# A change to a kernel

A Trainium2 kernel in raw Bass. Each change is traced through the code before it is run; then its result is given, and at the end why.

## The inputs

From the reference program:

~~~python
kernel_name = 'mk_hybrid_d1_jaxref_r8_6d8276'
~~~

The reference program's inputs, by name, type and shape:

~~~text
L0_attn_a_x: float32 [4, 1024, 256]
L0_attn_a_W_rvk: float32 [768, 256]
L0_attn_a_W_out: float32 [256, 256]
L0_attn_a_time_decay: float32 [256]
L0_attn_a_time_first: float32 [256]
L0_attn_b_wq: float32 [256, 256]
L0_attn_b_bq: float32 [256]
L0_attn_b_wk: float32 [256, 256]
L0_attn_b_bk: float32 [256]
L0_attn_b_wv: float32 [256, 256]
L0_attn_b_bv: float32 [256]
L0_attn_b_wg: float32 [256, 256]
L0_attn_b_bg: float32 [256]
L0_attn_b_wo: float32 [256, 256]
L0_attn_b_bo: float32 [256]
L0_attn_b_gn_w: float32 [256]
L0_attn_b_gn_b: float32 [256]
L0_attn_b_gamma: float32 [16]
L0_ffn_router_w: float32 [256, 64]
L0_ffn_router_bias: float32 [64]
L0_ffn_wg: float32 [64, 256, 64]
L0_ffn_wu: float32 [64, 256, 64]
L0_ffn_wd: float32 [64, 64, 256]
L0_ffn_swg: float32 [2, 256, 256]
L0_ffn_swu: float32 [2, 256, 256]
L0_ffn_swd: float32 [2, 256, 256]
~~~

## The kernel

This version passes the check below. Parts that the changes do not touch are left out, as marked.

~~~python
from contextlib import ExitStack
import concourse.bass as bass
from concourse import mybir
P = 128
F32 = mybir.dt.float32
BF16 = mybir.dt.bfloat16
I32 = mybir.dt.int32
U32 = mybir.dt.uint32
ALU = mybir.AluOpType
ACT = mybir.ActivationFunctionType
AX_X = mybir.AxisListType.X
EPS = 1e-5
class Arena:
    def __init__(self, tensor, floats):
        self.tensor, self.floats, self.at = tensor, floats, 0
    def take(self, *shape, at=None):
        n = 1
        for s in shape:
            n *= s
        start = self.at if at is None else at
        assert start + n <= self.floats, (start, n, self.floats)
        if at is None:
            self.at += n
        piece = self.tensor[:, start:start + n]
        if len(shape) == 2:
            piece = piece.rearrange("p (a b) -> p a b", a=shape[0])
        if len(shape) == 3:
            piece = piece.rearrange("p (a b c) -> p a b c", a=shape[0], b=shape[1])
        if len(shape) == 4:
            piece = piece.rearrange("p (a b c d) -> p a b c d", a=shape[0], b=shape[1], c=shape[2])
        return piece
class Sems:
    def __init__(self, nc, ctx, phase):
        self.nc, self.phase, self.known = nc, phase, {}
        ctx.callback(self.release)
    def __call__(self, name):
        if name not in self.known:
            self.known[name] = self.nc.alloc_semaphore(name=f"{self.phase}_{name}")
# ... lines 39 to 42 left out
class Chain:
    def __init__(self, engine, sem, per_turn=0, turn=0, before=0):
        self.engine, self.sem, self.n = engine, sem, 0
        self.base = per_turn * turn + before
# ... lines 47 to 54 left out
def one_tile(ap, t):
    names = " ".join("abc"[:len(ap.shape) - 2])
    return ap[(slice(None), bass.ds(t, 1)) + (slice(None),) * (len(ap.shape) - 2)].rearrange(
        f"p o {names} -> p (o {names.split()[0]}) {' '.join(names.split()[1:])}")
def time_mix(nc, k, x, w_rvk, w_out, time_decay, time_first):
    B, T, C = x.shape
    TB = T // P
    CH = C // P
    N = 512
# ... lines 64 to 66 left out
    RING = 4
    R_MIN = 36.0
    assert T == 2 * N and CH == 2 and BLK == 4 and 2 * C == N
    arena = k.arena
    arena.at = 0
# ... lines 72 to 87 left out
    delta = arena.take(RING, N)
    wa = arena.take(RING, N)
    wb = arena.take(RING, N)
    a2 = arena.take(RING, N)
    b2 = arena.take(RING, N)
    er = arena.take(RING, N)
    vs = arena.take(RING, N)
    num = arena.take(RING, N)
# ... lines 96 to 100 left out
    with ExitStack() as ctx:
        sem = Sems(nc, ctx, "mix")
        rkv = [[ctx.enter_context(nc.psum_tensor(f"mix_{g}{c}", [P, N], F32)) for g in "kvr"] for c in range(2)]
        banks = [ctx.enter_context(nc.psum_tensor(f"mix_{g}", [P, N], F32)) for g in ("tp", "op")]
        block = ctx.enter_context(nc.Block())
        @block.sync
        def _(sp):
# ... lines 108 to 114 left out
        def _(act):
# ... lines 116 to 124 left out
            def copy_transposes(g):
                for c in range(CH):
                    act.wait_ge(sem("tp_full"), CH * g + c + 1)
                    act.activation(xnt[:, g % 2, c, :], banks[c][:, :], ACT.Copy).then_inc(sem("tp_read"), 1)
            def exps(n):
                c, i = place(n)[2], n % RING
                _, pv, pr = rkv[n % 2]
# ... lines 132 to 135 left out
                steps.step(act.activation(vs[:, i, :], pv[:, :], ACT.Copy))
# ... lines 137 to 147 left out
            def invert(n):
                i = n % RING
# ... lines 150 to 163 left out
        def _(pe):
            pe.wait_ge(k.const_ready, k.CONSTS)
            def transposes(g):
                for c in range(CH):
# ... lines 168 to 171 left out
                    for j in range(BLK):
                        if c == 0:
                            pe.wait_ge(sem("xn_ready"), BLK * g + j + 1)
                        last = pe.transpose(banks[c][:, j * P:(j + 1) * P], xn[:, g % 2, j, c * P:(c + 1) * P], k.ident[:, :])
                    last.then_inc(sem("tp_full"), 1)
            def project(n):
# ... lines 178 to 181 left out
                for which, bank in zip((2, 1, 0), rkv[n % 2]):
                    at = which * C + c * P
                    for half in range(CH):
                        last = pe.matmul(bank[:, :], wrvk[:, half, at:at + P], xnt[:, g % 2, half, :],
                                         start=half == 0, stop=half == CH - 1)
                last.then_inc(sem("rkv_ready"), 1)
            def output(g):
                pe.wait_ge(sem("y_ready"), CH * (g + 1))
                for i, bank in enumerate(banks):
# ... lines 191 to 193 left out
                    for j in range(2):
                        at = (2 * i + j) * P
                        for half in range(CH):
                            last = pe.matmul(bank[:, j * C:(j + 1) * C], yt[:, g % 2, half, at:at + P], wout[:, half, :],
                                             start=half == 0, stop=half == CH - 1)
                    last.then_inc(sem("op_full"), 1)
# ... lines 200 to 212 left out
        def _(pool):
# ... lines 214 to 219 left out
            def sums(n):
                b, h, c = place(n)
                i, before = n % RING, slice(h * N, (h + 1) * N)
                pool.wait_ge(sem("pq_ready"), n + 1)
                pool.wait_ge(sem("exp1"), n + 1)
                pool.tensor_tensor(num[:, i, :], wa[:, i, :], p[:, b % 2, c, before], ALU.mult)
                steps.step(pool.tensor_tensor(wa[:, i, :], wa[:, i, :], q[:, b % 2, c, before], ALU.mult))
                steps.step(pool.tensor_tensor(vs[:, i, :], wb[:, i, :], vs[:, i, :], ALU.mult))
# ... lines 228 to 231 left out
                pool.tensor_tensor(wa[:, i, :], wa[:, i, :], er[:, i, :], ALU.mult).then_inc(sem("sums_ready"), 1)
# ... lines 233 to 239 left out
        def _(dve):
            dve.memset(r_min, R_MIN).then_inc(sem("setup"), 1)
            for c in range(CH):
                dve.memset(o[:, c, 0:1], -1e38).then_inc(sem("setup"), 1)
                for turn in range(2):
                    dve.memset(p[:, turn, c, 0:1], 0.0).then_inc(sem("setup"), 1)
                    dve.memset(q[:, turn, c, 0:1], 0.0).then_inc(sem("setup"), 1)
            SETUP = 1 + 5 * CH
            steps = Chain(dve, sem("steps"))
            def leads():
# ... lines 250 to 252 left out
                steps.step(dve.tensor_scalar(fall, decay, -1.0, None, ALU.mult))
                steps.link(dve.tensor_tensor(lead, first, decay, ALU.subtract))
                steps.link(dve.tensor_scalar(minus_lead, lead, -1.0, None, ALU.mult))
# ... lines 256 to 265 left out
            def normalise(g):
# ... lines 267 to 269 left out
                for j in range(BLK):
                    dve.tensor_scalar(xn[:, g % 2, j, :], k.res[:, BLK * g + j, :], moments[:, g, j, 0:1],
                                      rstd[:, g, j:j + 1], ALU.subtract, ALU.mult).then_inc(sem("xn_ready"), 1)
            def differences(n):
                _, h, c = place(n)
                before, after = slice(h * N, (h + 1) * N), slice(h * N + 1, (h + 1) * N + 1)
# ... lines 276 to 279 left out
                dve.scalar_tensor_tensor(delta[:, n % RING, :], pk[:, :], decay[:, c:c + 1], o[:, c, before],
                                         ALU.add, ALU.subtract).then_inc(sem("delta_ready"), 1)
            def states(n):
                b, h, c = place(n)
                i, after, start = n % RING, slice(h * N + 1, (h + 1) * N + 1), slice(h * N, h * N + 1)
                dve.wait_ge(sem("exp2"), n + 1)
                steps.step(dve.tensor_tensor(bv2, b2[:, i, :], vs[:, i, :], ALU.mult))
                steps.step(dve.tensor_tensor_scan(q[:, b % 2, c, after], a2[:, i, :], b2[:, i, :], q[:, b % 2, c, start],
                                                  ALU.mult, ALU.add))
                dve.wait_ge(sem("steps"), steps.n - 1)
                steps.link(dve.tensor_tensor_scan(p[:, b % 2, c, after], a2[:, i, :], bv2, p[:, b % 2, c, start],
                                                  ALU.mult, ALU.add))
                dve.sem_inc(sem("pq_ready"), 1)
            def outputs(n):
                dve.wait_ge(sem("inverse"), n + 1)
                dve.tensor_tensor(yt[:, n // CH % 2, n % CH, :], num[:, n % RING, :], wa[:, n % RING, :], ALU.mult)\
# ... lines 296 to 323 left out
class Slots:
    NO_PAIR = 2.0
    TAIL = 4
    def __init__(self, nc, tokens, width, experts, choices):
# ... lines 328 to 332 left out
        self.expert = nc.dram_tensor("slots_expert", (self.tiles,), I32, kind="Internal").ap()
class Choices:
    def __init__(self, k, sem, ring):
        self.k, self.sem, self.ring = k, sem, ring
# ... lines 337 to 342 left out
    def add_pair(self, dve, pair, turn, place):
        k = self.k
        for i in range(self.K):
            for j in range(2):
                if i == 0:
                    dve.wait_ge(self.sem(f"in{place + j}"), 16 * turn + 16)
# ... lines 349 to 351 left out
                weight = k.gate[:, bass.ds(2 * pair + j, 1), i:i + 1].rearrange("p o i -> p (o i)")
                dve.scalar_tensor_tensor(tile, self.ring[:, place + j, i, :], weight, tile, ALU.mult, ALU.add)\
# ... lines 354 to 356 left out
def experts(nc, k, phase, zeroed, router_w, router_bias, w_gu, w_d, sw_gu, sw_d, out=None):
    NT, D = k.res.shape[1], k.res.shape[2]
    E = router_w.shape[1]
    F = w_d.shape[1]
    K = 4
    KH = D // P
    BLK = 4
    N = BLK * P
# ... lines 365 to 368 left out
    arena = k.arena
    arena.at = 0
# ... lines 371 to 373 left out
    wd = arena.take(E, D, at=0)
# ... lines 375 to 379 left out
    wgu = arena.take(KH, E, 2 * F)
    after_big = arena.at
    arena.at = big
    hot = [arena.take(NT * E // 2).bitcast(BF16).rearrange("p (t e) -> p t e", e=E) for _ in range(K)]
# ... lines 384 to 386 left out
    before = arena.take(E, NT)
# ... lines 388 to 397 left out
    tile_expert = arena.take(2)
    tile_expert_i = arena.take(2).bitcast(I32)
    passed = arena.take(2, E)
    assert arena.at <= after_big
    arena.at = after_big
    slot = arena.take(NT, K).bitcast(I32)
    pair = arena.take(NT, K).bitcast(I32)
    gate = k.gate
    expert_row = arena.take(NX).bitcast(I32)
    at_experts = arena.at
    logit = arena.take(NT, E)
    choice = arena.take(NT, 8)
    sgu = arena.take(KH, 2 * SH * P)
    sd = arena.take(SH, D)
    rw = arena.take(KH, E)
    bias = arena.take(BLK, E)
    stats = arena.take(BLK, 6)
    moments = arena.take(2, BLK, 2)
    rstd = arena.take(2, BLK)
    xs_at = arena.at
    xs = arena.take(2, BLK, D)
    xst_at = arena.at
    xst = arena.take(KH, N)
    biased = arena.take(BLK, E)
    row_max = arena.take(BLK)
    best = arena.take(BLK, 8)
    which = arena.take(BLK, 8).bitcast(U32)
    assert SH <= 2 * BLK * D // N
    sg = arena.take(2, N, at=xst_at)
    sht = arena.take(SH, N, at=xs_at)
    arena.at = at_experts
    XRING, YRING = 8, 4
    xin = arena.take(XRING, 2, W)
    goes_to = arena.take(XRING, 2).bitcast(I32)
    xt = arena.take(2, 2 * KH * P)
    weights = arena.take(2, 2, KH, 2 * F)
# ... lines 434 to 439 stand in the diff
    with ExitStack() as ctx:
        sem = Sems(nc, ctx, phase + "_route")
        tp = [ctx.enter_context(nc.psum_tensor(f"{phase}_tp{h}", [P, N], F32)) for h in range(KH)]
        lg = ctx.enter_context(nc.psum_tensor(f"{phase}_lg", [P, BLK, E], F32))
        ranks = ctx.enter_context(nc.psum_tensor(f"{phase}_ranks", [P, 2, BLK * E], F32))
        gate_ps = [ctx.enter_context(nc.psum_tensor(f"{phase}_gate{i}", [P, N], F32)) for i in range(2)]
        up_ps = [ctx.enter_context(nc.psum_tensor(f"{phase}_up{i}", [P, N], F32)) for i in range(2)]
        down_ps = [bank[:, :].rearrange("p (j d) -> p j d", d=D) for bank in tp]
        SUMS = K - 1
        block = ctx.enter_context(nc.Block())
        @block.sync
        def _(sp):
            sp.dma_start(rw, router_w.rearrange("(h p) n -> p h n", p=P)).then_inc(sem("rw"), 16)
            for j in range(BLK):
                sp.dma_start(bias[:, j, :], router_bias.rearrange("(o e) -> o e", o=1).to_broadcast([P, E]))\
                    .then_inc(sem("rw"), 16)
            sp.dma_start(sgu, sw_gu.rearrange("(h p) n -> p h n", p=P)).then_inc(sem("shared_w"), 16)
            sp.dma_start(sd, sw_d.rearrange("(j p) n -> p j n", p=P)).then_inc(sem("shared_w"), 16)
            sp.wait_ge(sem("tile_expert"), 1)
            sp.dma_start(slots.expert.rearrange("(p j) -> p j", j=2), tile_expert_i[0:NX // 2])\
                .then_inc(sem("expert_out"), 16)
            sp.wait_ge(sem("expert_out"), 16)
            sp.dma_start(expert_row[0:1], slots.expert.rearrange("(o n) -> o n", o=1)).then_inc(sem("expert_in"), 16)
            sp.wait_ge(sem("dispatched"), 1)
            sp.dma_start(wgu, w_gu.rearrange("(h p) e n -> p h e n", p=P)).then_inc(sem("wgu"), 16)
            def load_down(first, end):
                sp.dma_start(wd[0:F, first:end], w_d[first:end].rearrange("e f d -> f e d")).then_inc(sem("wd"), 16)
            sp.wait_ge(sem("scattered0"), 16 * K * NT // 2)
            load_down(0, WD_HALF)
            sp.wait_ge(sem("gu_full"), SH * (NB - 1))
            load_down(WD_XNT, WD_LAST)
            sp.wait_ge(sem("gu_full"), SH * NB)
            load_down(WD_LAST, E)
            sp.wait_ge(sem("scattered1"), 16 * K * NT // 2)
            load_down(WD_HALF, WD_XNT)
            sp.wait_ge(sem("expert_in"), 16)
            sp.wait_ge(sem("wgu"), 16)
            sp.wait_ge(sem("wd"), 4 * 16)
        @block.tensor
        def _(pe):
            pe.wait_ge(sem("rw"), 16 * (1 + BLK))
            def score(n, place):
                for h in range(KH):
                    pe.wait_ge(sem("tp_read"), KH * n + h + 1)
                    for j in range(BLK):
                        if h == 0:
                            pe.wait_ge(sem("xs_ready"), BLK * n + j + 1)
                        last = pe.transpose(tp[h][:, j * P:(j + 1) * P], xs[:, place, j, h * P:(h + 1) * P], k.ident[:, :])
                    last.then_inc(sem("tp_full"), 1)
                pe.wait_ge(sem("xst_ready"), KH * n + KH)
                pe.wait_ge(sem("lg_read"), n + 1)
                for j in range(BLK):
                    for h in range(KH):
                        last = pe.matmul(lg[:, j, :], xst[:, h, j * P:(j + 1) * P], rw[:, h, :],
                                         start=h == 0, stop=h == KH - 1)
                last.then_inc(sem("lg_full"), 1)
            def rank(n):
                pe.wait_ge(sem("sum_steps"), SUMS * (n + 1))
                pe.wait_ge(sem("counts_read"), 2 * n + 2)
                here = bass.ds(n * BLK * E, BLK * E)
# ... lines 500 to 502 left out
            def gate_up(n, j):
                pe.wait_ge(sem("sht_ready"), SH * n + j + 1)
                for bank, at in ((gate_ps[j % 2], j * P), (up_ps[j % 2], (SH + j) * P)):
                    for h in range(KH):
                        last = pe.matmul(bank[:, :], sgu[:, h, at:at + P], xnt[:, h, bass.ds(N * n, N)],
                                         start=h == 0, stop=h == KH - 1)
                last.then_inc(sem("gu_full"), 1)
            def down(n):
                for j, ms in ((0, range(SH - 1)), (2, range(SH - 1)), (0, [SH - 1]), (1, range(SH)),
# ... lines 512 to 515 left out
                    for m in ms:
                        last = pe.matmul(down_ps[j // 2][:, j % 2, :], sht[:, m, j * P:(j + 1) * P], sd[:, m, :],
                                         start=m == 0, stop=m == SH - 1, skip_group_check=True)
                    if j % 2 == 1:
                        last.then_inc(sem("down_full"), 1)
# ... lines 521 to 540 left out
        def _(act):
# ... lines 542 to 544 left out
            def transposed(n, place, is_first=False):
                if not is_first:
                    act.wait_ge(sem("lg_full"), n)
                for h in range(KH):
                    act.wait_ge(sem("tp_full"), KH * n + h + 1)
                    act.activation(xst[:, h, :], tp[h][:, :], ACT.Copy).then_inc(sem("xst_ready"), 1)
                    act.activation(xnt[:, h, bass.ds(N * n, N)], tp[h][:, :], ACT.Copy).then_inc(sem("tp_read"), 1)
                act.activation(xn[:, bass.ds(BLK * n, BLK), 0:D], xs[:, place], ACT.Copy).then_inc(sem("xn_kept"), 1)
            def exp(n):
                act.wait_ge(sem("shifted"), n + 1)
                tiles = logit[:, bass.ds(BLK * n, BLK), :]
                act.activation(tiles, tiles, ACT.Exp).then_inc(sem("exps"), 1)
            def keep_counts(n):
                tiles = bass.ds(BLK * n, BLK)
                act.wait_ge(sem("counted"), n + 1)
                act.sem_inc(sem("counts_come"), 1)
                act.activation(pos[:, tiles, :], ranks[:, 0, :].rearrange("p (t e) -> p t e", e=E), ACT.Copy)\
                    .then_inc(sem("counts_read"), 1)
                act.activation(count[:, :, tiles], ranks[:, 1, :].rearrange("p (t e) -> p e t", e=E), ACT.Copy)\
# ... lines 564 to 589 left out
        def _(pool):
# ... lines 591 to 597 left out
            def add_choices(n):
                steps = Chain(pool, sem("sum_steps"), SUMS, n)
                tiles = bass.ds(BLK * n, BLK)
# ... lines 601 to 619 left out
            pool.iota(pair, [[K * P, NT], [1, K]], base=0, channel_multiplier=K).then_inc(sem("pair"), 1)
            pool.memset(xn[:, :, D + 1:W], 0.0).then_inc(sem("pair"), 1)
            pool.wait_ge(sem("pair"), 2)
            pool.wait_ge(sem("xn_kept"), NB)
            HALF = NT // 2
            for i in range(K):
                pool.wait_ge(sem("slots_ready"), i + 1)
                for half in range(2):
                    if i:
                        pool.wait_ge(sem(f"scattered{half}"), 16 * HALF * i)
                    tiles = slice(half * HALF, (half + 1) * HALF)
# ... lines 631 to 633 left out
                    for t in range(half * HALF, (half + 1) * HALF):
                        pool.indirect_dma_start(out=slots.x, in_=xn[:, t, :], in_offset=None,
                                                out_offset=bass.IndirectOffsetOnAxis(ap=slot[:, t, i:i + 1], axis=0))\
# ... lines 637 to 640 left out
        def _(dve):
# ... lines 642 to 656 left out
            def normalise(n, place, xs_used=True):
# ... lines 658 to 662 left out
                for j in range(BLK):
                    dve.tensor_scalar(xs[:, place, j, :], one_tile(k.res, BLK * n + j), moments[:, place, j, 0:1],
                                      rstd[:, place, j:j + 1], ALU.subtract, ALU.mult).then_inc(sem("xs_ready"), 1)
            def choose(n):
                steps = Chain(dve, sem("top_steps"), 2 * BLK + 4, n)
                tiles = bass.ds(BLK * n, BLK)
# ... lines 669 to 690 left out
            def multiply(n, j):
                dve.wait_ge(sem("sg_ready"), SH * n + j + 1)
                dve.tensor_tensor(sht[:, j, :], sg[:, j % 2, :], up_ps[j % 2][:, :], ALU.mult)\
                    .then_inc(sem("sht_ready"), 1)
            def add_down(n):
                for j in range(2):
                    dve.wait_ge(sem("down_full"), 2 * n + j + 1)
                    tiles = k.res[:, bass.ds(BLK * n + 2 * j, 2), :]
# ... lines 699 to 724 left out
            c.link(dve.tensor_tensor_scan(before.rearrange("p e t -> p (e t)"), restart.rearrange("p e t -> p (e t)"),
                                          count.rearrange("p e t -> p (e t)"), 0.0, ALU.mult, ALU.add))
# ... lines 727 to 730 left out
            c.link(dve.tensor_tensor_scan(ends, restart[:, 0, 1:2].to_broadcast([P, E]), tiles_f, 0.0,
                                          ALU.mult, ALU.add))
            c.link(dve.tensor_tensor(base, ends, tiles_f, ALU.subtract))
            c.link(dve.tensor_scalar(base, base, float(P), None, ALU.mult))
# ... lines 735 to 738 left out
            for i in range(K):
                c.link(dve.tensor_tensor(picked, hot[i], pos, ALU.mult))
# ... lines 741 to 749 left out
                    multiply(1, 0)
                if i == 1:
                    multiply(1, 2)
                if i == 3:
                    add_down(1)
                    multiply(2, 0)
            dve.wait_ge(sem("tile_no"), 1)
            HALF = NX // 2
            c.link(dve.tensor_tensor(passed[0:HALF], tile_no[0:HALF].unsqueeze(2).to_broadcast([HALF, 2, E]),
                                     ends[0:HALF].unsqueeze(1).to_broadcast([HALF, 2, E]), ALU.is_ge))
            c.link(dve.tensor_reduce(tile_expert[0:HALF], passed[0:HALF], AX_X, ALU.add))
            c.link(dve.tensor_scalar(tile_expert_i[0:HALF], tile_expert[0:HALF], float(E - 1), None, ALU.min))
            dve.sem_inc(sem("tile_expert"), 1)
            dve.wait_ge(sem("exps"), NB)
            for i in range(K):
                if i < 2:
                    multiply(2, i + 1)
                c.link(dve.tensor_tensor(picked, hot[i], logit, ALU.mult))
                if i == 1:
                    multiply(2, 3)
                if i == 3:
                    multiply(3, 0)
                c.link(dve.tensor_reduce(gate[:, :, i], picked, AX_X, ALU.add))
                if i == 2:
                    add_down(2)
            multiply(3, 1)
            multiply(3, 2)
            c.link(dve.tensor_reduce(gate_sum, gate, AX_X, ALU.add))
            c.link(dve.reciprocal(gate_sum, gate_sum))
            multiply(3, 3)
            c.link(dve.tensor_tensor(gate, gate, gate_sum.unsqueeze(2).to_broadcast([P, NT, K]), ALU.mult))
            dve.sem_inc(sem("dispatched"), 1)
            add_down(3)
            with dve.Fori(4, NB) as n:
                for j in range(SH):
                    multiply(n, j)
                add_down(n)
# ... lines 787 to 794 stand in the diff
        LAG = 3
        assert NP % RING == 0
        block = ctx.enter_context(nc.Block())
        def all_steps(engine, step, lag):
            for s in range(RING):
                step(0, s, s)
            with engine.Fori(1, NP // RING) as g:
                for r in range(RING):
                    step(g, r, None)
            for s in range(NP, NP + lag):
                step(s // RING, s % RING, s)
        def pair_of(g, r, s, back):
            if s is not None and not 0 <= s - back < NP:
                return None
            turn = g if r >= back else g - 1
            place = (r - back) % RING
            return RING * turn + place, turn, place
        def load_experts(engine, held, g, pairs):
            row = expert_row[0:1, bass.ds(2 * (RING * g + pairs[0]), 2 * len(pairs))]
            _, values = nc.values_load_multi_w_load_instructions(
                row, engines=[engine], min_val=0, max_val=E - 1,
                skip_runtime_bounds_check_because="tile_expert is a count of experts, cut off at E - 1")
            for at, pair in enumerate(pairs):
                held[pair] = values[2 * at:2 * at + 2]
        @block.sync
        def _(sp):
            def step(g, r, s):
                n, _, place = pair_of(g, r, s, 0)
                if s is None:
                    sp.wait_ge(sem("xt_full"), n + 1 - XRING)
                    sp.wait_ge(sem("numbers_kept"), n + 1 - XRING)
                sp.dma_start(xin[:, place], x_v[bass.ds(n, 1)].rearrange("s p t d -> p (s t) d"))\
                    .then_inc(sem(f"x_in{place}"), 16)
            all_steps(sp, step, 0)
            for place in range(YRING):
                sp.wait_ge(sem(f"y_out{place}"), 32 * NP // YRING)
        @block.gpsimd
        def _(pool):
            for n in range(NP):
                pool.wait_ge(sem("numbers_kept"), n + 1)
                pool.wait_ge(sem("y_read"), 2 + n + 1)
                for j in range(2):
                    pool.indirect_dma_start(
                        out=slots.y, in_=ytile[:, n % YRING, j, :], in_offset=None, bounds_check=slots.pairs - 1,
                        oob_is_err=False, out_offset=bass.IndirectOffsetOnAxis(
                            ap=goes_to[:, n % XRING, j:j + 1], axis=0))\
# ... lines 841 to 852 stand in the diff
                    pe.wait_ge(sem(f"x_in{place}"), 16 * turn + 16)
                    pe.wait_ge(sem("xt_read"), n + 1)
                    for j in range(2):
                        for h in range(KH):
                            last = pe.transpose(xt_ps[place % 2][:, (j * KH + h) * P:(j * KH + h + 1) * P],
                                                xin[:, place, j, h * P:(h + 1) * P], k.ident[:, :])
                    last.then_inc(sem("xt_full"), 1)
                pair = pair_of(g, r, s, 1)
                if pair is not None:
                    n, turn, place = pair
                    pe.wait_ge(sem("weights_ready"), 2 * (n + 1))
                    pe.wait_ge(sem("xt_read"), 2 + n + 1)
                    pe.wait_ge(sem("ht_ready"), n + 1)
                    for j in range(2):
                        for h in range(KH):
                            last = pe.matmul(h_ps[place % 2][:, j * P:(j + 1) * P], weights[:, place % 2, j, h, :],
                                             xt[:, place % 2, (j * KH + h) * P:(j * KH + h + 1) * P],
                                             start=h == 0, stop=h == KH - 1)
                    last.then_inc(sem("h_full"), 1)
# ... lines 872 to 891 stand in the diff
                    act.wait_ge(sem("xt_full"), n + 1)
                    if s is None or s >= 2:
                        act.wait_ge(sem("h_full"), n - 1)
                    act.activation(xt[:, place % 2], xt_ps[place % 2][:, :], ACT.Copy).then_inc(sem("xt_read"), 1)
                pair = pair_of(g, r, s, 1)
                if pair is not None:
                    n, turn, place = pair
                    act.wait_ge(sem("h_full"), n + 1)
# ... lines 900 to 906 stand in the diff
            dve.sem_inc(sem("y_read"), 2)
            held = {}
            def step(g, r, s):
                if r in (0, RING // 2) and (s is None or s < NP):
                    load_experts(mybir.EngineType.DVE, held, g, range(r, r + RING // 2))
                pair = pair_of(g, r, s, 0)
                if pair is not None:
                    n, turn, place = pair
                    if s is None or s >= 2:
                        dve.wait_ge(sem("h_full"), n - 1)
                        dve.sem_inc(sem("weights_free"), 1)
                    for j in range(2):
                        dve.tensor_copy(weights[:, place % 2, j],
                                        wgu[:, :, bass.ds(held[r][j], 1), :].rearrange("p h o n -> p h (o n)"))\
                            .then_inc(sem("weights_ready"), 1)
                pair = pair_of(g, r, s, 1)
                if pair is not None:
                    n, turn, place = pair
                    dve.wait_ge(sem(f"x_in{place}"), 16 * turn + 16)
                    dve.tensor_copy(goes_to[:, place, :], xin[:, place, :, D].bitcast(I32)).then_inc(sem("numbers_kept"), 1)
# ... lines 927 to 941 stand in the diff
        return
    with ExitStack() as ctx:
        sem = Sems(nc, ctx, phase + "_sum")
        choices = Choices(k, sem, chosen_y)
        block = ctx.enter_context(nc.Block())
        @block.vector
        def _(dve):
            with dve.Fori(0, NT // G) as g:
                for pair in range(G // 2):
                    choices.add_pair(dve, G // 2 * g + pair, g, 2 * pair)
        @block.sync
        def _(sp):
            OUTS = NT // G
            view = out.rearrange("b (t p) c -> p (b t) c", p=P)
            for t in range(NT):
                choices.load(sp, t)
            for g in range(OUTS):
                tiles = slice(g * G, (g + 1) * G)
                sp.wait_ge(sem("added"), K * G * (g + 1))
                sp.dma_start(view[:, tiles, :], k.res[:, tiles, :]).then_inc(sem("stored"), 16)
            sp.wait_ge(sem("stored"), 16 * OUTS)
def retention(nc, k, w_qk, w_vg, w_o, b_q, b_k, b_vg, b_o, gn_w, gn_b, gamma, batches):
    B = batches
    NT, D = k.res.shape[1], k.res.shape[2]
    TB = NT // B
    HEADS = gamma.shape[0]
    DH = D // HEADS
    CH = D // P
    HC = HEADS // CH
    GR = 4
    BLK = 4
    N = BLK * P
    T = TB * P
    H = TB // BLK
    COUNT = float(T * DH)
    assert DH * 2 * GR == P and H == 2 and CH == 2
    arena = k.arena
    arena.at = 0
# ... lines 980 to 1010 left out
    update = arena.take(CH, P)
# ... lines 1012 to 1019 left out
    with ExitStack() as ctx:
        sem = Sems(nc, ctx, "ret")
        choices = Choices(k, sem, chosen_y)
        def bank(name):
            return ctx.enter_context(nc.psum_tensor(f"ret_{name}", [P, N], F32))
# ... lines 1025 to 1047 left out
        block = ctx.enter_context(nc.Block())
        @block.sync
        def _(sp):
            def rows(dst, src, width):
# ... lines 1052 to 1068 left out
            rows(bias_v, b_vg[0:D], D)
            rows(bias_o, b_o, D)
# ... lines 1071 to 1074 left out
            for c in range(CH):
                for par in range(2):
                    src = bass.AP(tensor=powers_dram.tensor, offset=(c * HC + par) * W + 1,
                                  ap=[[1, P], [2 * W, GR], [1, P]])
                    sp.dma_start(turned[:, :, c, par, :], src).then_inc(sem("decay"), 16)
                src = bass.AP(tensor=powers_dram.tensor, offset=c * HC * W + P + 1, ap=[[W, HC], [0, DH], [1, P]])
# ... lines 1081 to 1086 left out
        def _(pe):
            pe.wait_ge(sem("w"), 16 * LOADS)
            def transpose_x(b, h, first=False):
                pe.wait_ge(sem("tp_read"), tp_project(b, h, first) + 1)
                for c in range(CH):
                    for j in range(BLK):
                        if c == 0:
                            pe.wait_ge(sem("xn_ready"), TB * b + BLK * h + j + 1)
                        last = pe.transpose(tpx[c][:, j * P:(j + 1) * P], xn[:, BLK * h + j, c * P:(c + 1) * P],
                                            k.ident[:, :])
                    last.then_inc(sem("tp_full") if c == 0 else sem("tx_full"), 1)
            def project(b, h, uses):
                pe.wait_ge(sem("xnt_ready"), CH * (H * b + h + 1))
                for m in uses:
# ... lines 1101 to 1104 left out
                    if m < PJ_T:
                        weights = wqk[:, :, m * P:(m + 1) * P] if m < 2 * CH else wvg[:, :, D + (m - 2 * CH) * P:][:, :, 0:P]
                        for c in range(CH):
                            last = pe.matmul(pj[m % 2][:, :], weights[:, c], xnt[:, h, c, :], start=c == 0, stop=c == CH - 1)
                    else:
                        for i in range(2):
                            j = 2 * (m - PJ_T) + i
                            for c in range(CH):
                                last = pe.matmul(pj[m % 2][:, i * D:(i + 1) * D], xnt[:, h, c, j * P:(j + 1) * P],
                                                 wvg[:, c, 0:D], start=c == 0, stop=c == CH - 1)
                    last.then_inc(sem("pj_full"), 1)
            def chunks(b):
                def output_of(j):
# ... lines 1118 to 1123 left out
                    for c in range(CH):
                        cols = slice(c * P, (c + 1) * P)
                        pe.matmul(bank[:, cols], state[:, j % 2, c, :], qst[:, c, j * P:(j + 1) * P],
                                  start=True, stop=False, skip_group_check=True)
                        for g in range(GR):
                            for par in range(2):
                                last = pe.matmul(bank[32 * g:32 * (g + 1), cols],
# ... lines 1131 to 1133 left out
                    last.then_inc(sem("rt_full"), 1)
# ... lines 1135 to 1137 left out
                for j in range(TB):
                    here = slice(j * P, (j + 1) * P)
                    pe.wait_ge(sem("tp_read"), tp_chunks(b) + j + 1)
                    for c in range(CH):
                        last = pe.transpose(tp[:, c * P:(c + 1) * P], kt[:, c, here], k.ident[:, :])
                    last.then_inc(sem("tp_full"), 1)
                    for c in range(CH):
                        for g in range(GR):
                            if c == 0:
                                pe.wait_ge(sem("sc_read"), GR * (TB * b + j) + g + 1)
                            rows = slice(2 * DH * g, 2 * DH * (g + 1))
                            last = pe.matmul(sc[g][:, 2 * c * P:2 * (c + 1) * P].rearrange("p (q n) -> p q n", q=2),
                                             kt[rows, c, here], qm[rows, c, :, here], start=True, stop=True)
                            if c == CH - 1:
                                last.then_inc(sem("sc_full"), 1)
                    if j:
                        output_of(j - 1)
                    if j < TB - 1:
                        pe.wait_ge(sem("up_read"), UP_TURN * b + j + 1)
                        pe.wait_ge(sem("kd_ready"), TB * b + j + 1)
                        for c in range(CH):
                            v_of_half = values[:, j, GR * c:GR * (c + 1), :].rearrange("p g (s d) -> p g s d", d=DH)[:, :, 0:3:2, :]
                            last = pe.matmul(up[:, c * P:(c + 1) * P], kd[:, j % 2, c * P:(c + 1) * P],
                                             v_of_half, start=True, stop=True)
                        last.then_inc(sem("up_full"), 1)
# ... lines 1163 to 1167 left out
            def output(b):
                for i in range(TB // 2):
# ... lines 1170 to 1172 left out
                    for j in range(2):
                        for c in range(CH):
                            at = (2 * i + j) * P
                            last = pe.matmul(outs[i % 2][:, j * D:(j + 1) * D], ret[:, c, at:at + P], wo[:, c, :],
                                             start=c == 0, stop=c == CH - 1)
                    last.then_inc(sem("rt_full"), 1)
# ... lines 1179 to 1203 left out
        def _(act):
            act.preload_act_table(ACT.Silu)
            act.wait_ge(sem("w"), 16 * LOADS)
            def copy_xt(b, h, first=False):
                act.wait_ge(sem("tp_full"), tp_project(b, h, first) + 1)
                act.activation(xnt[:, h, 0, :], tpx[0][:, :], ACT.Copy).then_inc(sem("tp_read"), 1)
                act.wait_ge(sem("tx_full"), H * b + h + 1)
                act.activation(xnt[:, h, 1, :], tpx[1][:, :], ACT.Copy).then_inc(sem("tx_read"), 1)
# ... lines 1212 to 1214 left out
            def add_bias(b, h, uses):
                for m in uses:
# ... lines 1217 to 1225 left out
                    else:
                        act.activation(gates[:, m % CH, bass.ds(T * b + h * N, N)], pj[m % 2][:, :], ACT.Silu, bias=bias)\
                            .then_inc(sem("pjt_read"), 1)
            def chunks(b):
                for j in range(TB):
                    act.wait_ge(sem("rt_full"), RT_TURN * b + j + 1)
                    act.activation(ret[:, :, j * P:(j + 1) * P], rts[j % 2][:, 0:D].rearrange("p (c n) -> p c n", c=CH), ACT.Copy)\
# ... lines 1233 to 1244 left out
            for g in range(GR):
                act.wait_ge(sem("decay_turned"), g + 1)
                act.activation(decay[:, g].rearrange("p c q n -> p (c q n)"), sc[g][:, :], ACT.Copy)\
# ... lines 1248 to 1258 left out
        def _(pool):
# ... lines 1260 to 1277 left out
            def decay_q(b, h):
                pool.wait_ge(sem("pjt_read"), pjt_project(b, h) + CH)
                for c in range(CH):
                    q4 = qt[:, c, h * N:(h + 1) * N].rearrange("p (j n) -> p j n", n=P)
                    s4 = qst[:, c, h * N:(h + 1) * N].rearrange("p (j n) -> p j n", n=P)
                    pool.tensor_tensor(s4, q4, q_decay[:, c, :].unsqueeze(1).to_broadcast([P, BLK, P]), ALU.mult)\
                        .then_inc(sem("qst_ready"), 1)
            def add_output_bias(b):
                pool.wait_ge(sem("choices_added"), b + 1)
                tiles = k.res[:, bass.ds(TB * b, TB), :]
# ... lines 1288 to 1309 left out
        def _(dve):
# ... lines 1311 to 1327 left out
            def normalise(b, h):
                dve.wait_ge(sem("rstd_ready"), H * b + h + 1)
                for j in range(BLK):
                    t = BLK * h + j
                    dve.tensor_scalar(xn[:, t, :], one_tile(k.res, TB * b + t), moments[:, j, 0:1], rstd[:, j:j + 1],
                                      ALU.subtract, ALU.mult).then_inc(sem("xn_ready"), 1)
# ... lines 1334 to 1338 left out
            def keep_values(b, h):
                for m in range(PJ_T, PJ_USES):
                    dve.wait_ge(sem("pj_full"), pj_project(b, h) + m + 1)
                    for i in range(2):
                        t = BLK * h + 2 * (m - PJ_T) + i
                        place = values[:, t].rearrange("p g (s d) -> p g s d", d=DH)[:, :, 0:3:2, :]
                        last = dve.tensor_tensor(place, pj[m % 2][:, i * D:(i + 1) * D].rearrange("p (g s d) -> p g s d", s=2, d=DH),
                                                 bias_v.rearrange("p (g s d) -> p g s d", s=2, d=DH), ALU.add)
                    last.then_inc(sem("pjv_read"), 1)
            def chunk(b, j):
# ... lines 1349 to 1352 left out
                for c in range(CH):
                    last = dve.tensor_tensor(
                        kd[:, j % 2, c * P:(c + 1) * P].rearrange("p (g q d) -> p g q d", g=GR, q=2),
                        tp[:, c * P:(c + 1) * P].rearrange("p (g q d) -> p g q d", g=GR, q=2),
                        decay[:, :, c, :, P - 1:P].to_broadcast([P, GR, 2, DH]), ALU.mult)
                last.then_inc(sem("tp_read"), 1)
                dve.wait_ge(sem("tp_read"), 1 + tp_chunks(b) + j + 1)
                dve.sem_inc(sem("kd_ready"), 1)
                for g in range(GR):
                    dve.wait_ge(sem("sc_full"), GR * (TB * b + j) + g + 1)
                    dve.tensor_tensor(masked[:, j % 2, g, :], sc[g][:, :], decay[:, g].rearrange("p c q n -> p (c q n)"),
                                      ALU.mult).then_inc(sem("sc_read"), 1)
# ... lines 1365 to 1369 left out
                if j < TB - 1:
                    dve.wait_ge(sem("up_full"), UP_TURN * b + j + 1)
                    dve.tensor_tensor(update, up[:, 0:2 * P].rearrange("p (c n) -> p c n", c=CH),
                                      blocks.unsqueeze(1).to_broadcast([P, CH, P]), ALU.mult).then_inc(sem("up_read"), 1)
                    dve.wait_ge(sem("up_read"), 1 + UP_TURN * b + j + 1)
                    for c in range(CH):
                        steps.step(dve.scalar_tensor_tensor(state[:, (j + 1) % 2, c, :], state[:, j % 2, c, :],
                                                            q_decay[:, c, P - 1:P], update[:, c, :], ALU.mult, ALU.add))
# ... lines 1378 to 1382 left out
            def mean(b):
                dve.wait_ge(sem("rt_full"), RT_TURN * b + TB + 1)
                dve.tensor_scalar(minus_mean, rt[:, 0:CH], -1.0 / COUNT, None, ALU.mult).then_inc(sem("rt_read"), 1)
                dve.wait_ge(sem("rt_read"), 1 + RT_TURN * b + TB + 1)
                dve.sem_inc(sem("mean_ready"), 1)
            def variance(b):
                dve.wait_ge(sem("rt_full"), RT_TURN * b + TB + 2)
                dve.tensor_scalar(group_scale, rt[:, 0:CH], 1.0 / COUNT, EPS, ALU.mult, ALU.add)\
# ... lines 1391 to 1393 left out
            def gate(b):
                steps = Chain(dve, sem("gate_steps"), 1 + CH, b)
                dve.wait_ge(sem("group_rstd"), b + 1)
                steps.link(dve.tensor_tensor(group_scale, group_scale, gnw, ALU.mult))
                for c in range(CH):
                    steps.step(dve.tensor_scalar(ret[:, c], ret[:, c], minus_mean[:, c:c + 1], group_scale[:, c:c + 1],
                                                 ALU.add, ALU.mult))
                steps.settled()
                for c in range(CH):
                    dve.scalar_tensor_tensor(ret[:, c], ret[:, c], gnb[:, c:c + 1], gates[:, c, bass.ds(T * b, T)],
                                             ALU.add, ALU.mult).then_inc(sem("gated"), 1)
            def output(b):
                dve.wait_ge(sem("bias_added"), b + 1)
                for i in range(TB // 2):
                    dve.wait_ge(sem("rt_full"), RT_TURN * b + TB + 2 + i + 1)
                    tiles = k.res[:, bass.ds(TB * b + 2 * i, 2), :]
# ... lines 1410 to 1416 left out
            while m < P:
                c.link(dve.tensor_scalar(powers[0:HEADS, P + m + 1:P + 2 * m + 1], powers[0:HEADS, P + 1:P + m + 1],
                                         powers[0:HEADS, P + m:P + m + 1], None, ALU.mult))
# ... lines 1420 to 1424 left out
            for m in range(CH):
                c.step(dve.tensor_scalar(bias_m[:, m], parity, bias_t[:, 0, m:m + 1], None, ALU.mult))
# ... lines 1427 to 1452 left out
            with dve.Fori(0, B - 1) as b:
                chunks(b)
                sum_rows(b)
                add_choices(b + 1, 2)
                add_choices(b + 1, 3)
                mean(b)
                statistics(b + 1, 1)
                normalise(b + 1, 1)
                keep_values(b + 1, 0)
                variance(b)
                gate(b)
                keep_values(b + 1, 1)
                output(b)
            chunks(B - 1, last_one=True)
            sum_rows(B - 1)
            mean(B - 1)
            variance(B - 1)
            gate(B - 1)
            output(B - 1)
            dve.wait_ge(sem("rt_read"), 1 + RT_TURN * B)
class Kept:
    CONSTS = 6
    def __init__(self, nc, ctx):
        def sb(name, shape, dt):
            return ctx.enter_context(nc.sbuf_tensor(name, shape, dt))
        self.nc = nc
        self.ident = sb("ident", [P, P], F32)
        self.gate = sb("gate", [P, 32, 4], F32)[:, :, :]
        self.ones_bf = sb("ones_bf", [P, P], BF16)
        self.tri_bf = sb("tri_bf", [P, P], BF16)
        self.iota64 = sb("iota64", [P, 64], F32)
        self.minus_half = sb("minus_half", [P, 64], F32)
        self.zero = sb("empty_slots", [P, 4 * (256 + Slots.TAIL)], F32)
        self.const_made = ctx.enter_context(nc.semaphore("const_made"))
        self.const_ready = ctx.enter_context(nc.semaphore("const_ready"))
        self.res = sb("residual", [P, 32, 256], F32)
# ... lines 1489 to 1495 stand in the diff
        rows = self.slots.x.rearrange("(n p r) d -> n p (r d)", p=P, r=4)
        for n in range(self.ZEROINGS) if parts is None else parts:
            sp.dma_start(rows[n], self.zero[:, :]).then_inc(self.slots_zeroed, 16)
    def make_constants(self, pool):
        made = self.const_made
        pool.memset(self.ident[:, :], 0.0).then_inc(made, 1)
        pool.memset(self.tri_bf[:, :], 1.0).then_inc(made, 1)
        pool.memset(self.ones_bf[:, :], 1.0).then_inc(made, 1)
        pool.memset(self.minus_half[:, :], -0.5).then_inc(made, 1)
        pool.memset(self.zero[:, :], 0.0).then_inc(made, 1)
        pool.iota(self.iota64[:, :], [[1, 64]], base=0, channel_multiplier=0,
                  allow_small_or_imprecise_dtypes=True).then_inc(made, 1)
        pool.wait_ge(made, self.CONSTS)
        pool.affine_select(out=self.ident[:, :], in_=self.ident[:, :], compare_op=ALU.not_equal, fill=1.0, base=0,
                           pattern=[[-1, P]], channel_multiplier=1).then_inc(self.const_ready, 1)
        pool.affine_select(out=self.tri_bf[:, :], in_=self.tri_bf[:, :], compare_op=ALU.is_gt, fill=0.0, base=0,
                           pattern=[[1, P]], channel_multiplier=-1).then_inc(self.const_ready, 1)
        pool.memset(self.zero[:, :].rearrange("p (r d) -> p r d", r=4)[:, :, 256:], Slots.NO_PAIR)\
            .then_inc(self.const_ready, 1)
        pool.wait_ge(self.const_ready, 3)
        pool.sem_inc(self.const_ready, self.CONSTS - 3)
def program(nc, x, w_rvk, w_out, time_decay, time_first, w_qk, w_vg, w_o, b_q, b_k, b_vg, b_o, gn_w, gn_b, gamma,
            router_w, router_bias, w_gu, w_d, sw_gu, sw_d, out):
    with ExitStack() as ctx:
        k = Kept(nc, ctx)
        time_mix(nc, k, x, w_rvk, w_out, time_decay, time_first)
        experts(nc, k, "moe1", 16 * k.ZEROINGS, router_w, router_bias, w_gu, w_d, sw_gu, sw_d)
        retention(nc, k, w_qk, w_vg, w_o, b_q, b_k, b_vg, b_o, gn_w, gn_b, gamma, x.shape[0])
        experts(nc, k, "moe2", 2 * 16 * k.ZEROINGS, router_w, router_bias, w_gu, w_d, sw_gu, sw_d, out=out)
def kernel(**inputs):
    import numpy as np
    import concourse.bacc as bacc
    from concourse.bass_utils import run_bass_kernel_spmd
    a, b, f = "L0_attn_a_", "L0_attn_b_", "L0_ffn_"
    g = {n: np.asarray(v) for n, v in inputs.items()}
    D = g[a + "x"].shape[-1]
    def joined(w):
        return np.transpose(w, (1, 0, 2)).reshape(D, -1)
    arrays = {
# ... lines 1535 to 1552 left out
        "w_d": g[f + "wd"],
# ... lines 1554 to 1563 left out
~~~

## The check

Each version is built for the chip and then run in the instruction-level simulator with its race detector on. The run must end, and the outputs must be finite and agree with the reference within bounds. A version can fail by a data race, a semaphore race, a deadlock, NaN or inf, wrong values, a read of memory that it has not written, or a refusal by the build. The simulator fills memory that was never written with NaN and refuses most reads of bytes that still belong to an earlier tile.

## Change 1, to the kernel above

~~~diff
--- before.py
+++ after.py
@@ -434,6 +434,7 @@
     sig = arena.take(2, 2 * P)
     ht = arena.take(2, 2 * P)
     ytile = arena.take(YRING, 2, D)
+    wd_pair = arena.take(2, D)
     arena.at = at_experts
     G = 8
     chosen_y = arena.take(G, K, D)
@@ -787,8 +788,9 @@
             dve.wait_ge(sem("down_read"), 2 + 2 * NB)
     with ExitStack() as ctx:
         sem = Sems(nc, ctx, phase + "_exp")
-        xt_ps, h_ps, y_ps = [[ctx.enter_context(nc.psum_tensor(f"{phase}_{g}{i}", [P, 512], F32))
-                              for i in range(2)] for g in ("ext", "eh", "ey")]
+        xt_ps, h_ps = [[ctx.enter_context(nc.psum_tensor(f"{phase}_{g}{i}", [P, 512], F32))
+                        for i in range(2)] for g in ("ext", "eh")]
+        y_ps = [ctx.enter_context(nc.psum_tensor(f"{phase}_ey{i}", [P, 2, 512], F32)) for i in range(2)]
         x_v = slots.x.rearrange("(s t p) d -> s p t d", p=P, t=2)
         NP = NX // 2
         RING = XRING
@@ -841,12 +843,7 @@
                         .then_inc(sem(f"y_out{n % YRING}"), 16)
         @block.tensor
         def _(pe):
-            held = {}
             def step(g, r, s):
-                if r == 0 and s != 0:
-                    load_experts(mybir.EngineType.PE, held, g, range(-LAG, 0))
-                if r == 0 and (s is None or s < NP):
-                    load_experts(mybir.EngineType.PE, held, g, range(0, RING - LAG))
                 pair = pair_of(g, r, s, 0)
                 if pair is not None:
                     n, turn, place = pair
@@ -872,20 +869,25 @@
                 pair = pair_of(g, r, s, 3)
                 if pair is not None:
                     n, turn, place = pair
-                    expert = held[r - 3]
                     pe.wait_ge(sem("ht_ready"), 2 + n + 1)
+                    pe.wait_ge(sem("wd_ready"), n + 1)
                     pe.wait_ge(sem("y_read"), n + 1)
                     for j in range(2):
-                        last = pe.matmul(y_ps[place % 2][:, j * D:(j + 1) * D], ht[0:F, place % 2, j * P:(j + 1) * P],
-                                         wd[0:F].rearrange("f e d -> f (e d)")[:, bass.ds(expert[j] * D, D)],
-                                         start=True, stop=True)
+                        rows = slice(j * F, (j + 1) * F)
+                        last = pe.matmul(y_ps[place % 2][:, j, 0:D], ht[rows, place % 2, j * P:(j + 1) * P],
+                                         wd_pair[rows, place % 2, :], start=True, stop=True)
                     last.then_inc(sem("y_full"), 1)
             all_steps(pe, step, LAG)
         @block.scalar
         def _(act):
             act.preload_act_table(ACT.Silu)
             act.sem_inc(sem("xt_read"), 2)
+            held = {}
             def step(g, r, s):
+                if r == 0 and s != 0:
+                    load_experts(mybir.EngineType.Activation, held, g, range(-2, 0))
+                if r == 2 and (s is None or s < NP):
+                    load_experts(mybir.EngineType.Activation, held, g, range(0, RING - 2))
                 pair = pair_of(g, r, s, 0)
                 if pair is not None:
                     n, turn, place = pair
@@ -900,7 +902,17 @@
                     act.wait_ge(sem("ht_ready"), n + 1)
                     act.activation(sig[F:2 * F, place % 2], h_ps[place % 2][0:F, 0:2 * P], ACT.Silu)\
                         .then_inc(sem("sig_ready"), 1)
-            all_steps(act, step, 1)
+                pair = pair_of(g, r, s, 2)
+                if pair is not None:
+                    n, turn, place = pair
+                    if s is None or s >= 4:
+                        act.wait_ge(sem("y_full"), n - 1)
+                    for j in range(2):
+                        copied = act.activation(wd_pair[j * F:(j + 1) * F, place % 2, :],
+                                                wd[0:F, bass.ds(held[r - 2][j], 1), :].rearrange("p o n -> p (o n)"),
+                                                ACT.Copy)
+                    copied.then_inc(sem("wd_ready"), 1)
+            all_steps(act, step, 2)
         @block.vector
         def _(dve):
             dve.sem_inc(sem("ht_ready"), 2)
@@ -927,15 +939,19 @@
                     dve.wait_ge(sem("sig_ready"), n + 1)
                     if s is None or s >= 3:
                         dve.wait_ge(sem("y_full"), n - 1)
-                    dve.tensor_tensor(ht[0:F, place % 2], sig[F:2 * F, place % 2], h_ps[place % 2][F:2 * F, 0:2 * P],
-                                      ALU.mult).then_inc(sem("ht_ready"), 1)
+                    for j in range(2):
+                        cols = slice(j * P, (j + 1) * P)
+                        product = dve.tensor_tensor(ht[j * F:(j + 1) * F, place % 2, cols],
+                                                    sig[F:2 * F, place % 2, cols], h_ps[place % 2][F:2 * F, cols],
+                                                    ALU.mult)
+                    product.then_inc(sem("ht_ready"), 1)
                 pair = pair_of(g, r, s, 3)
                 if pair is not None:
                     n, turn, place = pair
                     dve.wait_ge(sem("y_full"), n + 1)
                     if s is None or s >= YRING + 3:
                         dve.wait_ge(sem(f"y_out{place % YRING}"), 32 * (RING // YRING * turn + place // YRING))
-                    dve.tensor_copy(ytile[:, place % YRING].rearrange("p j d -> p (j d)"), y_ps[place % 2][:, :])\
+                    dve.tensor_copy(ytile[:, place % YRING], y_ps[place % 2][:, :, 0:D])\
                         .then_inc(sem("y_read"), 1)
             all_steps(dve, step, LAG)
     if out is None:
@@ -1489,7 +1505,7 @@
         self.slots = Slots(nc, 32 * P, 256, 64, 4)
         self.ZEROINGS = self.slots.tiles // 4
         self.slots_zeroed = ctx.enter_context(nc.semaphore("slots_zeroed"))
-        floats = 43008
+        floats = 43264
         self.arena = Arena(sb("arena", [P, floats], F32), floats)
     def zero_slots(self, sp, parts=None):
         sp.wait_ge(self.const_ready, self.CONSTS)
~~~

### Trace

1. Hunks in order.
- Arena: `wd_pair = arena.take(2, D)` after `ytile`.
- PSUM: `xt_ps, h_ps` stay one bank each; `y_ps` becomes two tensors `[P, 2, 512]`.
- PE: `held` and both `load_experts` calls leave. The y matmul gains `wait_ge(sem("wd_ready"), n + 1)`, reads `ht[rows]` and `wd_pair[rows]`, and writes `y_ps[..][:, j, 0:D]`.
- ACT: gains `held`, two loads, a copy stage at back 2, and lag 2 instead of 1.
- DVE: the product splits into two instructions on different output partitions; the y evacuation reads `[:, :, 0:D]`.
- Kept: `floats` goes from 43008 to 43264.

2. Does SBUF hold it? The arena is 43264 * 4 = 173056 bytes. The others are ident 512, gate 512, ones_bf 256, tri_bf 256, iota64 256, minus_half 256, zero 4 * 260 * 4 = 4160, residual 32768. The sum is 212032. The Trainium skill's SBUF page puts the usable size near 208 KiB, about 212,800 bytes, so about 800 bytes remain. It is tight, but the printed buffers fit.

3. Does the arena's assert hold? With D = 256, F = 64, KH = 2 and W taken as 260, the expert phase takes xin 4160, goes_to 16, xt 1024, weights 1024, sig 512, ht 512, ytile 2048, wd_pair 512: 9808. Ahead lie `wgu` (2 * 64 * 128 = 16384), slot and pair at 128 each, and expert_row (192 if NX is 192). The region before wgu is in left-out lines. If it is xn 8320 plus xnt 8192 = 16512, the end is 16512 + 16384 + 448 + 9808 = 43152, above the old 43008 and below 43264. That estimate agrees with the raised constant, but the left-out takes cannot be summed exactly.

4. PSUM: 2 + 2 + 2 * 2 = 8 banks, exactly eight. The route stack's tensors belong to an earlier `with ExitStack()`, which has exited. Each `[P, 2, 512]` fp32 tensor is 4096 bytes, so j = 0 and j = 1 have separate banks.

5. Two matmuls with K = 64 use rows 0:64 and 64:128, which are different row tiles and may run together. Would they collide? The PSUM page forbids different row tiles in one bank; the index `j` selects different banks, so no collision. Both operands start at the same partition, 0 or 64, and the output is [128, 256], 1 KiB. `start=True, stop=True` on each clears only its own bank. The single increment is on j = 1; the tensor engine page says matmuls complete in program order, so it covers j = 0.

6. Contents. DVE writes `ht[j*F:(j+1)*F, place % 2, cols]` with cols `j*P:(j+1)*P`; PE reads `ht[rows, place % 2, j*P:(j+1)*P]`. These are the same bytes. ACT writes `wd_pair[j*F:(j+1)*F, place % 2, :]` from `wd[0:F, expert, :]`, 64 by 256, and PE reads the same rows. The former read at `expert[j] * D` of `(e d)` is the same data. Unwritten quadrants of ht are never read.

7. Operand legality. For j = 1 DVE reads sig from partition 64 and h_ps from partition 64 and writes at 64; j = 0 writes at 0. Only one input is PSUM. ACT copies from partitions 0:64 to 64:128, the same kind of move as the existing silu from `h_ps[0:F]` to `sig[F:2 * F]`. The evacuation spans two banks in one DVE instruction, which the advanced-details page allows; shapes are [P, 2, 256] on both sides.

8. Expert indices on ACT. In the prologue, s = 0: `s != 0` is false, so nothing loads. s = 0 and 1: `pair_of(.., 2)` is None. s = 2: r = 2 loads pairs 0 to 5, and held[0] serves pair 0. s = 7 uses held[5], pair 5. In the loop at g = 1, r = 0: row start is 2 * (8 - 2) = 12, pairs 6 and 7; held[-2] is pair 6, held[-1] pair 7. r = 2 reloads 0 to 5, meaning pairs 8 to 13. Taking NP = 96, the epilogue s = 96 has g = 12, r = 0: start 188, four values, end 192. s = 97 uses held[-1], pair 95. Every index is loaded before use, in bounds.
Register load: ACT holds 4 + 12 = 16 values; PE formerly held 6 + 10 = 16 and DVE holds 8 + 8 = 16. One call now fetches 12 values where PE's largest was 10. The Trainium skill does not say whether a call has a cap; nothing printed sets one.

9. Is wd_pair overwritten while PE reads it? The copy for n at s = n + 2 waits `y_full >= n - 1` from s = 4, i.e. n = 2 waits 1, so tile 0 is done. n = 0 and 1 use fresh slots. n = 6 in the loop waits 5, tile 4 done. n = 95 waits 94, tile 93 done. Slot parity matches `place % 2`, since RING is even. The write is visible through `wd_ready >= n + 1`; two activations share one increment, on the second, and the engine is strict FIFO. The DVE pair likewise: the increment sits on the second product, and `keep_values` shows the same shape.

10. Are ht and y_ps reused safely? The product of n runs at back 1 and waits `y_full >= n - 1` from s = 3 (n = 2, value 1). PE's tile n waits `y_read >= n + 1`, which with the initial 2 means tile n - 2 was evacuated. h_ps is rewritten only after `ht_ready >= n + 1`, so product n - 2 finished both halves.

11. Can the new edges form a cycle? PE step s, tile s - 3, needs the wd copy of s - 3, at ACT step s - 1. That ACT step first needs `xt_full` s (PE step s - 1), `h_full` s - 1 (PE step s - 1), `ht_ready` s - 1 (product s - 4, DVE step s - 3), then `y_full` s - 4 (PE step s - 2). DVE step s needs silu s - 1 from ACT step s and y tile s - 3 from PE step s. ACT step s stage (c) needs y tile s - 4 from PE step s - 1. All edges go to earlier steps, or within s in the order PE, ACT, DVE. Start: PE step 3 tile 0 needs wd copy 0 from ACT step 2, which has no y wait. Tail: PE step 98 tile 95 needs the copy at ACT s = 97, which lag 2 reaches. The ACT silu stage is None at s = 97, so no extra wait appears. wd_ready ends at 96, matching.

12. Are wd and expert_row settled for ACT? SP waits `wd` at 4 * 16 and `expert_in` before the route block ends, and both reads come in a later block. `wd_ready` has one incrementing engine and every wait is `>=` on its in-order count. The removed PE loads had no waits of their own.

13. Weighing: the riskiest new access is the ACT write of `wd_pair` against PE's read two tiles earlier, closed by `act.wait_ge(sem("y_full"), n - 1)` with `wd_ready` on the other side. The row-tile hazard is closed by the separate banks of `y_ps`. What remains is space, about 800 bytes of slack and an arena sum with unseen parts. The forecast is a pass.

Verdict before the run: it passes the check (chance of passing: 87 in 100).

### Result

The version passed the check. It also gave the right result on a Trainium2 chip.

## Why change 1 passed

A near version failed with a data race:

~~~text
PsumBankConflict: PSUM bank conflict (core 0): PE WRITE(moe1_ey) and the earlier DVE READ(moe1_ey) both use PSUM bank 4, partitions 0-31, and nothing orders them: the earlier instruction is DVE instruction #564 and engine PE is only synchronized with DVE instructions through #560.
Prior Instruction I-5130 : DVE TensorCopy wait:S[moe1_exp_y_full]>=1 out=[dt.float32@arena_set+40592:[[43264, 128], [1, 512]]] in=[dt.float32@moe1_ey_set:[[1024, 128], [512, 2], [1, 256]]]  update:S[moe1_exp_y_read]++1
[cut]
~~~

From that version to this one:

~~~diff
--- before.py
+++ after.py
@@ -791,5 +791,5 @@
         xt_ps, h_ps = [[ctx.enter_context(nc.psum_tensor(f"{phase}_{g}{i}", [P, 512], F32))
                         for i in range(2)] for g in ("ext", "eh")]
-        y_ps = ctx.enter_context(nc.psum_tensor(f"{phase}_ey", [P, 2, 2, D], F32))
+        y_ps = [ctx.enter_context(nc.psum_tensor(f"{phase}_ey{i}", [P, 2, 512], F32)) for i in range(2)]
         x_v = slots.x.rearrange("(s t p) d -> s p t d", p=P, t=2)
         NP = NX // 2
@@ -875,5 +875,5 @@
                     for j in range(2):
                         rows = slice(j * F, (j + 1) * F)
-                        last = pe.matmul(y_ps[:, j, place % 2, :], ht[rows, place % 2, j * P:(j + 1) * P],
+                        last = pe.matmul(y_ps[place % 2][:, j, 0:D], ht[rows, place % 2, j * P:(j + 1) * P],
                                          wd_pair[rows, place % 2, :], start=True, stop=True)
                     last.then_inc(sem("y_full"), 1)
@@ -952,5 +952,5 @@
                     if s is None or s >= YRING + 3:
                         dve.wait_ge(sem(f"y_out{place % YRING}"), 32 * (RING // YRING * turn + place // YRING))
-                    dve.tensor_copy(ytile[:, place % YRING], y_ps[:, :, place % 2, :])\
+                    dve.tensor_copy(ytile[:, place % YRING], y_ps[place % 2][:, :, 0:D])\
                         .then_inc(sem("y_read"), 1)
             all_steps(dve, step, LAG)
~~~

Double buffering of `y_ps` is the easiest thing to break. PE at tile n waits `y_read` >= n + 1; with `dve.sem_inc(sem("y_read"), 2)` that proves only that tile n - 2 has been evacuated. DVE may therefore still be reading tile n - 1, so consecutive tiles must not share a bank.

The near version allocated `[P, 2, 2, D]` and wrote `y_ps[:, j, place % 2, :]`. One `[2, D]` block fills a 2 KiB bank, so bank j held both turns. The message shows DVE's tile 0 copy (`wait:S[moe1_exp_y_full]>=1`) reading with step 512 across both banks while PE writes `moe1_ey` in bank 4. The PE instruction is not printed; it is likely tile 1, which could pass on the initial 2 alone.

Here `y_ps[place % 2][:, j, 0:D]` gives each turn its own two banks, and `y_read` orders reuse two tiles later. Index j also separates the two 64-row matmuls, as the Trainium skill's PSUM page asks of different row tiles. The deciding rule, no unordered PE and DVE access to one bank and quadrant, stands in that page and in the message. The check and the chip run passed; the near version on a chip is not run.

The trace in hindsight. The forecast was right. Steps 4, 5 and 10 together decide it: `place % 2` and j each pick separate banks, and tile n waits for the evacuation of tile n - 2. Step 10 does not say outright that tile n - 1 may still be under DVE's read, which is what the near version exposed.

Step 3 rested on left-out takes, but the message confirms its estimate: `ytile` starts at 40592, plus 2048 gives 42640, plus 512 for `wd_pair` gives 43152, above 43008 and below 43264. Step 2's total recounts to 212032 bytes. The pass settles the space doubt and step 8's doubt about fetching 12 values in one call.

To carry over. When a change re-lays a double-buffered PSUM tile, work out which bank each turn falls in and compare it with how many tiles back the read semaphore reaches; matmuls on different row tiles need separate banks as well.
